# A change to a kernel

A Trainium2 kernel in Tile for eight cores. Each change is traced through the code before it is run; then its result is given, and at the end why.

## The inputs

From the reference program:

~~~python
kernel_name = 'mk_adaln_d1_jaxref_r8_2682d9'
_drawn_inputs = setup_float32
def setup_float32(seed: int=0):
    np.random.seed(seed)
    _w = jnp.asarray
    def _L0_attn_setup():
        import jax, jax.numpy as jnp
        import numpy as np
        DIM_IN, DIM_K, DIM_V, NH = (128, 128, 128, 16)
        DK, DV = (DIM_K // NH, DIM_V // NH)
        key = jax.random.key(0)
        kx, kq, kk, kv = jax.random.split(key, 4)
        x = jax.random.normal(kx, (4, 256, DIM_IN), dtype=jnp.float32)
        Wq = jax.random.normal(kq, (DIM_K, DIM_IN), dtype=jnp.float32) / np.sqrt(DIM_IN)
        Wk = jax.random.normal(kk, (DK, DIM_IN), dtype=jnp.float32) / np.sqrt(DIM_IN)
        Wv = jax.random.normal(kv, (DV, DIM_IN), dtype=jnp.float32) / np.sqrt(DIM_IN)
        return {'x': x, 'Wq': Wq, 'Wk': Wk, 'Wv': Wv}
    _L0_attn_in = _L0_attn_setup()
    def _L0_ffn_setup():
        import jax, jax.numpy as jnp
        import numpy as np
        TOP_K = 2
        key = jax.random.key(0)
        ks = jax.random.split(key, 6)
        B, T, H, E, F = (2, 256, 128, 8, 512)
        s = 0.02
        return {'hidden_states': jax.random.normal(ks[0], (B, T, H), dtype=jnp.float32), 'router_w': jax.random.normal(ks[1], (E, H), dtype=jnp.float32) * s, 'w1': jax.random.normal(ks[2], (E, F, H), dtype=jnp.float32) * s, 'b1': jax.random.normal(ks[3], (E, F), dtype=jnp.float32) * s, 'w2': jax.random.normal(ks[4], (E, H, F), dtype=jnp.float32) * s, 'b2': jax.random.normal(ks[5], (E, H), dtype=jnp.float32) * s}
    _L0_ffn_in = _L0_ffn_setup()
    _L0_c = _w((lambda *s: np.random.randn(*s).astype(np.float32) * 0.05)(8, 128))
    _L0_wmod = _w((lambda *s: np.random.randn(*s).astype(np.float32) * 0.05)(128, 6 * 128) * 128 ** (-0.5))
    _d = {'L0_attn_x': _L0_attn_in['x'], 'L0_attn_Wq': _L0_attn_in['Wq'], 'L0_attn_Wk': _L0_attn_in['Wk'], 'L0_attn_Wv': _L0_attn_in['Wv'], 'L0_ffn_router_w': _L0_ffn_in['router_w'], 'L0_ffn_w1': _L0_ffn_in['w1'], 'L0_ffn_b1': _L0_ffn_in['b1'], 'L0_ffn_w2': _L0_ffn_in['w2'], 'L0_ffn_b2': _L0_ffn_in['b2'], 'L0_c': _L0_c, 'L0_wmod': _L0_wmod}
    _x0 = _d['L0_attn_x']
    _d['L0_attn_x'] = jax.random.normal(jax.random.fold_in(jax.random.key(0), 1), (8, 512, 128), dtype=_x0.dtype)
    del _x0
    return _d
def setup_float32(seed=0):
    import zlib
    import numpy as np
    out = dict(_drawn_inputs(seed))
    spreads = {}
    factors = {'L0_ffn_router_w': 6.366,
     'L0_ffn_w1': 6.052,
     'L0_ffn_b1': 8.0,
     'L0_ffn_w2': 5.951,
     'L0_ffn_b2': 8.0}
    for name, (base, spread) in spreads.items():
        noise = np.random.default_rng([zlib.crc32(name.encode()), seed]).standard_normal(out[name].shape)
        drawn = base * np.exp(spread * noise) if base else spread * noise
        out[name] = jnp.asarray(drawn.astype(out[name].dtype))
    for name, factor in factors.items():
        out[name] = (out[name] * factor).astype(out[name].dtype)
    return out
def setup_inputs():
    return {k: jnp.asarray(v).astype(jnp.bfloat16) for k, v in setup_float32(0).items()}
~~~

## The kernel

This version passes the check below. Parts that the changes do not touch are left out, as marked.

~~~python
import dataclasses
import math
from contextlib import ExitStack, nullcontext
from concourse import mybir
import concourse.bass as bass
from concourse.masks import make_identity
from concourse.replica_groups import get_cc_xor_peer_info
AF = mybir.ActivationFunctionType
ALU = mybir.AluOpType
BF = mybir.dt.bfloat16
F32 = mybir.dt.float32
I32 = mybir.dt.int32
U32 = mybir.dt.uint32
SCALE = 8.0 ** -0.5
EPS = 1e-5
BOUND = 70.0
def input_shard_spec():
    cores = ("core_a", "core_b", "hbm")
    return {"L0_attn_x": (cores, None, None), "L0_c": (cores, None)}
def kernel(tc, ins, outs):
    nc = tc.nc
    out = outs[0]
    with (
        tc.tile_pool(name="const", bufs=1) as cp,
        tc.tile_pool(name="work", bufs=1) as wp,
        tc.tile_pool(name="pp", bufs=6) as pp,
        tc.tile_pool(name="dp", bufs=1, space=bass.MemoryType.DRAM) as dp,
        tc.tile_pool(name="ps_av", bufs=1, space=bass.MemoryType.PSUM) as ps_av,
        tc.tile_pool(name="ps_mm", bufs=1, space=bass.MemoryType.PSUM) as ps_mm,
        tc.tile_pool(name="ps_sc", bufs=3, space=bass.MemoryType.PSUM) as ps_sc,
    ):
        def mm_tile():
            return ps_mm.tile([128, 512], F32, name="mm")
        def av_tile():
            return ps_av.tile([128, 512], F32, name="av")
        def sc_tile():
            return ps_sc.tile([128, 1024], F32, name="sc")
        def body(stack):
            nc.scalar.preload_act_table_set("natural_log_exp_and_others")
            xt = cp.tile([128, 4, 128], BF, name="xt")
            x_d = ins["L0_attn_x"][0]
            nc.sync.dma_start(out=xt[:, 0:2, :], in_=x_d[0:256, :].rearrange("(p t) d -> p t d", t=2))
            c_col = cp.tile([128, 1], BF, name="c_col")
            nc.sync.dma_start(out=c_col[:], in_=ins["L0_c"][0:1, :].rearrange("o p -> p o"))
            wmod = cp.tile([128, 768], BF, name="wmod")
            nc.sync.dma_start(out=wmod[:], in_=ins["L0_wmod"][:, :])
            nc.sync.dma_start(out=xt[:, 2:4, :], in_=x_d[256:512, :].rearrange("(t p) d -> p t d", t=2))
            wk = cp.tile([8, 128], BF, name="wk")
            nc.sync.dma_start(out=wk[:], in_=ins["L0_attn_Wk"][:, :])
            wq = cp.tile([128, 128], BF, name="wq")
            nc.sync.dma_start(out=wq[:], in_=ins["L0_attn_Wq"][:, :])
            wv = cp.tile([8, 128], BF, name="wv")
            nc.sync.dma_start(out=wv[:], in_=ins["L0_attn_Wv"][:, :])
            rw = cp.tile([8, 128], BF, name="rw")
            nc.sync.dma_start(out=rw[:], in_=ins["L0_ffn_router_w"][:, :])
            b2n = cp.tile([8, 128], BF, name="b2n")
            nc.sync.dma_start(out=b2n[:], in_=ins["L0_ffn_b2"][:, :])
            w1t0 = cp.tile([128, 8, 512], BF, name="w1t0")
            w2t0 = cp.tile([128, 4, 8, 128], BF, name="w2t0")
            b1z = cp.tile([128, 8, 512], BF, name="b1z")
            ident = cp.tile([128, 128], BF, name="ident")
            make_identity(nc, ident[:])
            wqT = cp.tile([128, 152], BF, name="wqT")
            nc.gpsimd.memset(wqT[:, 128:152], 0.0)
            wkT = cp.tile([128, 128], BF, name="wkT")
            nc.gpsimd.memset(wkT[:], 0.0)
            vz = cp.tile([128, 4, 48], BF, name="vz")
            nc.gpsimd.memset(vz[:], 0.0)
            nc.gpsimd.memset(vz[:, :, 24:25], 1.0)
            epsc = cp.tile([128, 1], F32, name="epsc")
            nc.gpsimd.memset(epsc[:], EPS)
            identf = cp.tile([128, 128], F32, name="identf")
            nc.gpsimd.tensor_copy(identf[:], ident[:])
            ebase = cp.tile([128, 2], F32, name="ebase")
            nc.gpsimd.memset(ebase[:], math.e)
            mhalf = cp.tile([128, 2], F32, name="mhalf")
            nc.gpsimd.memset(mhalf[:], -0.5)
            iot = cp.tile([128, 8], F32, name="iot")
            nc.gpsimd.iota(iot[:], pattern=[[1, 8]], base=0, channel_multiplier=0, allow_small_or_imprecise_dtypes=True)
            pidx = cp.tile([128, 1], I32, name="pidx")
            nc.gpsimd.iota(pidx[:], pattern=[[1, 1]], base=0, channel_multiplier=1)
            econ = cp.tile([128, 128], F32, name="econ")
            nc.gpsimd.affine_select(econ[:], identf[:], pattern=[[0, 128]], compare_op=ALU.not_equal, fill=-1.0, base=-127, channel_multiplier=1)
            nc.gpsimd.memset(econ[:, 127:128], 0.0)
            onesf = cp.tile([128, 128], F32, name="onesf")
            nc.gpsimd.memset(onesf[:], 1.0)
            xn2f = [wp.tile([128, 2, 128], F32, name=f"xn2f{h}") for h in range(2)]
            wb = [wp.tile([128, 2, 128], BF, name=f"wb{h}") for h in range(2)]
# ... lines 89 to 91 left out
            ones16 = cp.tile([128, 32], BF, name="ones16")
# ... lines 93 to 95 left out
            b2r = cp.tile([128, 128], BF, name="b2r")
# ... lines 97 to 107 left out
            wg16 = cp.tile([128, 2, 128], BF, name="wg16")
# ... lines 109 to 113 left out
            mv = wp.tile([128, 4, 2], F32, name="mv1")
            rs1 = wp.tile([128, 4], F32, name="rs1")
            lnv = wp.tile([128, 4], F32, name="lnv")
            xn = wp.tile([128, 4, 128], BF, name="xn")
            hT = wp.tile([128, 512], BF, name="hT")
            kT = wp.tile([128, 512], BF, name="kT")
            qall = wp.tile([128, 4, 512], BF, name="qall")
            qT = [qall[:, j, :] for j in range(4)]
            def stats(t):
                st = wp.tile([128, 6], F32, name=f"st1{t}")
                nc.vector.bn_stats(st[:], xt[:, t, :])
                return st
            def rstd(a):
                s = slice(2 * a, 2 * a + 2)
                nc.scalar.activation(lnv[:, s], mv[:, s, 1], AF.Ln, bias=epsc[:])
                nc.scalar.activation(rs1[:, s], lnv[:, s], AF.Exp, scale=-0.5)
            def norm(t):
                nc.vector.tensor_scalar(xn[:, t, :], xt[:, t, :], mv[:, t, 0:1], rs1[:, t:t + 1], op0=ALU.subtract, op1=ALU.mult)
            def spin(o, n):
                nc.tensor.matmul(o[:, 0:n], lhsT=warm[:, 0:128], rhs=warm[:, 0:n], start=True, stop=True)
            def proj(o, w, half):
                nc.tensor.matmul(o, lhsT=w, rhs=hT[:, 256 * half:256 * half + 256], start=True, stop=True)
            def wqv(j):
                return wqT[:, 8 * j:8 * j + 128]
            with tc.manual_schedule(engines={mybir.EngineType.DVE}):
                warm = cp.tile([128, 512], BF, name="warm")
                nc.vector.memset(warm[:], 0.0)
                pj = sc_tile()
                for i in range(14):
                    spin(pj[:], 256)
                st = [stats(t) for t in range(2)]
                nc_ = wp.tile([128, 1], F32, name="nc_")
                nc.vector.tensor_scalar(nc_[:], c_col[:], -1.0, 80.0, op0=ALU.mult, op1=ALU.min)
                for t in range(2):
                    nc.vector.bn_aggr(mv[:, t, :], st[t][:])
                ec = wp.tile([128, 1], F32, name="ec")
                nc.scalar.activation(ec[:], nc_[:], AF.Exp)
                rstd(0)
                ec1 = wp.tile([128, 1], F32, name="ec1")
                nc.vector.tensor_scalar(ec1[:], ec[:], 1.0, None, op0=ALU.add)
                rc = wp.tile([128, 1], F32, name="rc")
                nc.vector.reciprocal(rc[:], ec1[:])
                sc = wp.tile([128, 1], BF, name="sc")
                nc.vector.tensor_tensor(sc[:], rc[:], c_col[:], op=ALU.mult)
                for t in range(2):
                    norm(t)
                pm, pw = mm_tile(), av_tile()
                pwb = pw[:].bitcast(BF)
                for i in range(2):
                    nc.tensor.matmul(pm[:, i:i + 1], lhsT=wmod[:, 128 * i:128 * i + 128], rhs=sc[:], start=True, stop=True)
                sa = cp.tile([128, 1], F32, name="sa")
                ca1 = cp.tile([128, 1], F32, name="ca1")
                nc.vector.tensor_scalar(ca1[:], pm[:, 1:2], 1.0, None, op0=ALU.add)
                nc.vector.tensor_copy(sa[:], pm[:, 0:1])
                pt = [sc_tile(), sc_tile()]
                def xpose(a):
                    ptb = pt[a][:].bitcast(BF)
                    for k in range(2):
                        nc.tensor.transpose(ptb[:, 128 * k:128 * k + 128], xn[:, 2 * a + k, :], ident[:])
                def modul(a):
                    ptb = pt[a][:].bitcast(BF)
                    nc.vector.tensor_scalar(hT[:, 256 * a:256 * a + 256], ptb[:, 0:256], ca1[:], sa[:], op0=ALU.mult, op1=ALU.add)
                spin(pt[0][:], 256)
                xpose(0)
                nc.tensor.transpose(pwb[:, 128:136], wk[:], ident[0:8, 0:8])
                nc.tensor.transpose(pwb[:, 0:128], wq[:], ident[:])
                nc.scalar.copy(
                    wkT[:].rearrange("p (g d) -> p g d", g=4)[:, :, 0:8],
                    pwb[:, 128:136].unsqueeze(1).to_broadcast([128, 4, 8]),
                )
                nc.scalar.copy(wqT[:, 0:128], pwb[:, 0:128])
                st = [stats(t) for t in (2, 3)]
                modul(0)
                for t in range(2):
                    nc.vector.bn_aggr(mv[:, 2 + t, :], st[t][:])
                rstd(1)
                pk, pq = mm_tile(), av_tile()
                for i in range(2):
                    spin(pt[1][:], 256)
                proj(pk[:, 0:256], wkT[:], 0)
                proj(pq[:, 0:256], wqv(0), 0)
                for i in range(4):
                    spin(pt[1][:], 256)
                nc.vector.tensor_copy(kT[:, 0:256], pk[:, 0:256])
                nc.scalar.copy(qT[0][:, 0:256], pq[:, 0:256])
                for t in range(2):
                    norm(2 + t)
            pexp = {}
            def scores_mm(u, tl):
                half, j, ktp = u // 8, (u % 8) // 2, u % 2
                return [
                    lambda k=k, g=g: nc.tensor.matmul(
                        tl[g // 2][:, 512 * (g % 2) + 256 * k:512 * (g % 2) + 256 * k + 256],
                        lhsT=kT[32 * g:32 * g + 32, 128 * (2 * ktp + k):128 * (2 * ktp + k) + 128],
                        rhs=qT[j][32 * g:32 * g + 32, 256 * half:256 * half + 256],
                        start=True, stop=True)
                    for k in range(2) for g in range(4)]
            def scores(u):
                tl = [sc_tile(), sc_tile()]
                for f in scores_mm(u, tl):
                    f()
                pexp[u] = [pp.tile([128, 1024], BF, name="p") for _ in range(2)]
                for gp in range(2):
                    nc.scalar.activation(pexp[u][gp][:], tl[gp][:], AF.Exp, scale=SCALE)
            def av_mm(u, pav, ps):
                j, ktp = (u % 8) // 2, u % 2
                a, hh = divmod(j, 2)
                return [
                    lambda kt=kt, g=g: nc.tensor.matmul(
                        pav[32 * g:32 * g + 32, 256 * a:256 * a + 256],
                        lhsT=vz[:, kt, 16 - 16 * hh:48 - 16 * hh],
                        rhs=ps[g // 2][:, 512 * (g % 2) + 256 * (kt % 2):512 * (g % 2) + 256 * (kt % 2) + 256],
                        start=(hh == 0 and kt == 0), stop=(hh == 1 and kt == 3),
                        skip_group_check=True,
                        tile_position=(0, 32 * g))
                    for kt in (2 * ktp, 2 * ktp + 1) for g in range(4)]
            def av(u, pav):
                for f in av_mm(u, pav, pexp.pop(u)):
                    f()
            sqs = [wp.tile([128, 512], BF, name=f"sq{i}") for i in range(2)]
            nmx = wp.tile([128, 2], F32, name="nmx")
            def t_square():
                for i, t in enumerate((qT[0], kT[:])):
                    nc.gpsimd.tensor_tensor(sqs[i][:], t, t, op=ALU.mult)
            def t_norms(o):
                for t in range(4):
                    for i in range(2):
                        nc.tensor.matmul(o[:, 32 * t + 16 * i:32 * t + 16 * i + 16], lhsT=sqs[i][:, 128 * t:128 * t + 128], rhs=ones16[:, 16 * i:16 * i + 16], start=True, stop=True)
            def t_norms_max(o):
                v = o.rearrange("p (t i h) -> p i t h", t=4, i=2)
                for i in range(2):
                    nc.vector.tensor_reduce(nmx[:, i:i + 1], v[:, i, :, :], axis=mybir.AxisListType.XY, op=ALU.max)
            def t_flag():
# ... lines 247 to 251 left out
                top = wp.tile([1, 2], F32, name="top")
                nc.vector.tensor_reduce(top[:].unsqueeze(2), p[0:1, 0:256].rearrange("p (i t) -> p i t", i=2), axis=mybir.AxisListType.X, op=ALU.max)
                qk = wp.tile([1, 1], F32, name="qk")
                nc.vector.tensor_tensor(qk[:], top[:, 0:1], top[:, 1:2], op=ALU.mult)
                unsafe = wp.tile([1, 1], I32, name="unsafe")
# ... lines 257 to 259 left out
            def t_load(unsafe):
                engs = [mybir.EngineType.PE, mybir.EngineType.Activation, mybir.EngineType.DVE]
                flag = nc.values_load(unsafe[0:1, 0:1], engines=engs, min_val=0, max_val=1, skip_runtime_bounds_check_because="it is the result of a comparison")
                return flag
            sT, sV, sA = [tc.alloc_semaphore(n) for n in ("guard_pe", "guard_dve", "guard_act")]
            low = cp.tile([128, 1], F32, name="low")
            one8 = cp.tile([128, 1], F32, name="one8")
            nm = cp.tile([128, 128], BF, name="nm")
            nc.gpsimd.memset(nm[:], 0.0)
            tmod = cp.tile([128, 1], I32, name="tmod")
            nc.gpsimd.iota(tmod[:], pattern=[[1, 1]], base=0, channel_multiplier=1)
            def t_masks():
                nc.vector.tensor_scalar(tmod[:], pidx[:], 31, None, op0=ALU.bitwise_and)
                nc.vector.tensor_scalar(low[:], tmod[:], 8, None, op0=ALU.is_lt)
                nc.vector.tensor_scalar(one8[:], tmod[:], 8, None, op0=ALU.is_equal)
            def guard(flag, pav):
                with tc.If(flag > 0):
                    m = mm_tile()
                    ptb = m[:].bitcast(BF)[:, 0:128]
                    pt = [pp.tile([128, 1024], BF, name="p") for _ in range(2)]
                    rm = wp.tile([128, 4], F32, name="rm")
                    kz = wp.tile([128, 4, 512], BF, name="kz")
                    vw = wp.tile([128, 4, 240], BF, name="vw")
# ... lines 283 to 286 left out
                    def half_(g):
                        return slice(512 * (g % 2), 512 * (g % 2) + 512)
                    with tc.tile_critical(sync_engine=mybir.EngineType.DVE):
# ... lines 290 to 297 left out
                        def score(g, kcol, qcol):
                            for k in range(2):
                                te.matmul(m[:, 256 * k:256 * k + 256], lhsT=kzf[:, bass.ds(kcol + (128 * k + 512 * g), 128)], rhs=qf_[:, bass.ds(qcol, 256)], start=True, stop=True).then_inc(sT, 1)
# ... lines 301 to 314 left out
                        def spread():
                            for g in range(4):
                                ve.tensor_copy(kz[rows[g], g, :], kT[rows[g], :]).then_inc(sV, 1)
# ... lines 318 to 323 left out
                        with ve.Fori(0, 16) as n:
                            for g in range(4):
                                ve.wait_ge(sT, n * 5 + (g + 1))
                                ve.tensor_reduce(rm[:, g:g + 1], m[:], axis=mybir.AxisListType.X, op=ALU.max).then_inc(sV, 1)
                            ve.wait_ge(sV, n * 6 + 12)
                            ve.tensor_scalar(nm[:].rearrange("p (g d) -> p g d", g=4)[:, :, 8:9], rm[:].unsqueeze(2), -1.0, None, op0=ALU.mult).then_inc(sV, 1)
                            ve.wait_ge(sT, n * 5 + 5)
                            q_ = qf_[:, bass.ds(n * 128, 128)]
                            ve.scalar_tensor_tensor(q_, q_, low[:], ptb, op0=ALU.mult, op1=ALU.add).then_inc(sV, 1)
                        ve.wait_ge(sV, 104)
                        ve.tensor_scalar(kT[:], kT[:], one8[:], None, op0=ALU.add).then_inc(sV, 1)
                        ve.wait_ge(sV, 105)
                        spread()
                        with ae.Fori(0, 8) as i:
                            for g in range(4):
                                ae.wait_ge(sT, i * 16 + (82 + 2 * g))
                                ae.activation(pt[g // 2][:, half_(g)], m[:], AF.Exp, scale=SCALE).then_inc(sA, 1)
                        for i in range(2):
                            for g in range(4):
                                ae.wait_ge(sT, 210 + 8 * i + 2 * g)
                                ae.activation(pexp[8 + i][g // 2][:, half_(g)], m[:], AF.Exp, scale=SCALE).then_inc(sA, 1)
            gate16 = cp.tile([128, 2], F32, name="gate16")
            gbc = cp.tile([128, 1], F32, name="gbc")
            cb1 = cp.tile([128, 1], F32, name="cb1")
            sb_ = cp.tile([128, 1], F32, name="sb_")
            qb = cp.tile([128, 128], BF, name="qb")
            qf = cp.tile([128, 128], F32, name="qf")
            dgb = cp.tile([128, 128], F32, name="dgb")
            gbB = cp.tile([128, 128], F32, name="gbB")
            rwT = cp.tile([128, 8], F32, name="rwT")
            rwQ = cp.tile([128, 8], F32, name="rwQ")
            w1T = cp.tile([128, 8, 512], BF, name="w1T")
            w2T = cp.tile([128, 8, 4, 128], BF, name="w2T")
            def t_k1q1():
                p = mm_tile()
                proj(p[:, 0:256], wkT[:], 1)
                pw2 = av_tile()
                nc.tensor.transpose(pw2[:].bitcast(BF)[:, 0:8], wv[:], ident[0:8, 0:8])
                proj(pw2[:, 256:512], wqv(1), 0)
                nc.vector.tensor_copy(kT[:, 256:512], p[:, 0:256])
                nc.vector.tensor_copy(wvT[:], pw2[:].bitcast(BF)[:, 0:8])
                nc.vector.tensor_copy(qT[1][:, 0:256], pw2[:, 256:512])
            wvT = cp.tile([128, 8], BF, name="wvT")
            def t_vq2():
                p = mm_tile()
                spin(p, 256)
                spin(p, 256)
                for kt in range(4):
                    nc.tensor.matmul(p[:, 8 * kt:8 * kt + 8], lhsT=hT[:, 128 * kt:128 * kt + 128], rhs=wvT[:], start=True, stop=True)
                proj(p[:, 256:512], wqv(2), 0)
                nc.vector.tensor_copy(vz[:, :, 16:24], p[:, 0:32].rearrange("p (k d) -> p k d", k=4))
                nc.vector.tensor_copy(qT[2][:, 0:256], p[:, 256:512])
            def t_q3mod():
                p = mm_tile()
                spin(p, 512)
                spin(p, 256)
                proj(p[:, 0:256], wqv(3), 0)
                pb = p[:].bitcast(BF)
                nc.tensor.transpose(pb[:, 512:520], rw[:], ident[0:8, 0:8])
                for a in range(2):
                    nc.tensor.matmul(p[:, 384 + a:385 + a], lhsT=wg16[:, a, :], rhs=sc[:], start=True, stop=True)
                for o, i in ((2, 5), (3, 3), (4, 4)):
                    nc.tensor.matmul(p[:, 384 + o:385 + o], lhsT=wmod[:, 128 * i:128 * i + 128], rhs=sc[:], start=True, stop=True)
                nc.vector.tensor_copy(qT[3][:, 0:256], p[:, 0:256])
                nc.vector.tensor_copy(rwT[:], pb[:, 512:520])
                p = p[:, 384:389]
                md = wp.tile([128, 5], F32, name="md")
                nc.vector.tensor_copy(md[:], p[:, 0:5])
                nc.vector.tensor_scalar(cb1[:], md[:, 4:5], 1.0, None, op0=ALU.add)
                g3 = md[:, 0:3]
                sgn = wp.tile([128, 3], F32, name="sgn")
                nc.vector.tensor_scalar(sgn[:], g3, 0.0, 2.0, op0=ALU.is_ge, op1=ALU.mult)
                ngm = wp.tile([128, 3], F32, name="ngm")
                nc.vector.tensor_scalar(ngm[:], g3, -1.0, 0.25, op0=ALU.mult, op1=ALU.max)
                mag = wp.tile([128, 3], F32, name="mag")
                nc.vector.tensor_tensor(mag[:], g3, ngm[:], op=ALU.max)
                gt = wp.tile([128, 3], F32, name="gt")
                nc.vector.scalar_tensor_tensor(gt[:], sgn[:], -1.0, mag[:], op0=ALU.add, op1=ALU.mult)
                pm8 = wp.tile([128, 1], I32, name="pm8")
                nc.vector.tensor_scalar(pm8[:], pidx[:], 8, None, op0=ALU.bitwise_and)
                msk = wp.tile([128, 1], F32, name="msk")
                nc.vector.tensor_scalar(msk[:], pm8[:], 0, None, op0=ALU.is_equal)
                gm = wp.tile([128, 2], F32, name="gm")
                nc.vector.tensor_scalar(gm[:], gt[:, 0:2], 1.0, msk[:], op0=ALU.subtract, op1=ALU.mult)
                nc.vector.tensor_scalar(gate16[:], gm[:], 1.0, None, op0=ALU.add)
                nc.vector.tensor_copy(gbc[:], gt[:, 2:3])
                nc.vector.tensor_copy(sb_[:], md[:, 3:4])
                nc.vector.tensor_scalar(qf[:], econ[:], cb1[:], None, op0=ALU.mult)
                nc.vector.tensor_copy(qf[:, 127:128], sb_[:])
                nc.vector.tensor_copy(qb[:], qf[:])
                nc.vector.tensor_scalar(dgb[:], identf[:], gbc[:], None, op0=ALU.mult)
            def t_q4(j):
                p = mm_tile()
                spin(p, 512)
                proj(p[:, 0:256], wqv(j), 1)
                proj(p[:, 256:512], wqv(j + 1), 1)
                nc.vector.tensor_copy(qT[j][:, 256:512], p[:, 0:256])
                nc.vector.tensor_copy(qT[j + 1][:, 256:512], p[:, 256:512])
            def t_gbrw():
                p = mm_tile()
                spin(p, 256)
                nc.tensor.matmul(p[:, 0:128], lhsT=onesf[:], rhs=dgb[:], start=True, stop=True)
                nc.tensor.matmul(p[:, 128:136], lhsT=qf[:], rhs=rwT[:], start=True, stop=True)
                t_norms(p[:, 256:384])
                nc.vector.tensor_copy(gbB[:], p[:, 0:128])
                nc.vector.tensor_copy(rwQ[:], p[:, 128:136])
                t_norms_max(p[:, 256:384])
                nc.vector.tensor_tensor(b2r[0:8, :], b2n[:], gbB[0:8, :], op=ALU.mult)
            def t_w2(e):
                nc.gpsimd.tensor_tensor(
                    w2T[:, e, :, :], w2t0[:, :, e, :],
                    gbB[:].unsqueeze(1).to_broadcast([128, 4, 128]), op=ALU.mult)
            def t_w1(e, p=None, c0=0, c1=512, o=0):
                if p is None:
                    p = mm_tile()[:]
                    spin(p, 512)
                nc.tensor.matmul(p[:, o:o + c1 - c0], lhsT=qb[:], rhs=w1t0[:, e, c0:c1], start=True, stop=True)
                return lambda: nc.vector.tensor_tensor(w1T[:, e, c0:c1], p[:, o:o + c1 - c0], b1z[:, e, c0:c1], op=ALU.add)
            accS = [wp.tile([128, 2, 256], BF, name=f"accS{h}") for h in range(2)]
            x1 = [wp.tile([128, 2, 128], F32, name=f"x1{h}") for h in range(2)]
            xTb = [wp.tile([128, 256], BF, name=f"xTb{h}") for h in range(2)]
            xTf = [wp.tile([128, 256], F32, name=f"xTf{h}") for h in range(2)]
            acc = [wp.tile([128, 2, 128], F32, name=f"acc{h}") for h in range(2)]
            wts = [wp.tile([128, 2, 8], F32, name=f"wts{h}") for h in range(2)]
            def post_evac(h, pav, a):
                nc.vector.tensor_scalar(accS[h][:, a, :], pav[:, 256 * a:256 * a + 256], gate16[:, a:a + 1], None, op0=ALU.mult)
            mid = {}
            def post1(h, pt):
# ... lines 452 to 457 left out
                rec = wp.tile([128, 32], F32, name=f"rec{h}")
# ... lines 459 to 461 left out
                at = wp.tile([128, 32, 8], F32, name=f"at{h}")
# ... lines 463 to 467 left out
                mv2 = wp.tile([128, 2, 2], F32, name=f"mv2{h}")
                yield
                sts = [wp.tile([128, 6], F32, name=f"st2{h}{t}") for t in range(2)]
# ... lines 471 to 474 left out
                ve = wp.tile([128, 2], F32, name=f"ve{h}")
                nc.vector.tensor_scalar(ve[:], mv2[:, :, 1], EPS, None, op0=ALU.add)
                rs = wp.tile([128, 2], F32, name=f"rs2{h}")
                nc.gpsimd.tensor_tensor(rs[:], ve[:], mhalf[:], op=ALU.pow)
                mid[h] = mv2, rs
            def post1b(h):
                mv2, rs = mid[h]
                for t in range(2):
                    nc.vector.tensor_scalar(xn2f[h][:, t, 0:127], x1[h][:, t, 0:127], mv2[:, t, 0:1], rs[:, t:t + 1], op0=ALU.subtract, op1=ALU.mult)
            def post2(h, pt):
                for t in range(2):
                    nc.tensor.transpose(pt[:, 128 * t:128 * t + 128], xn2f[h][:, t, :], identf[:])
                yield
                nc.vector.tensor_copy(xTf[h][:], pt[:, 0:256])
                yield
                nc.vector.tensor_copy(xTb[h][:], pt[:, 0:256])
            def post3(h, pt):
# ... lines 492 to 495 left out
                mx = wp.tile([128, 2, 8], F32, name=f"mx{h}")
                ix = wp.tile([128, 2, 8], U32, name=f"ix{h}")
# ... lines 498 to 500 left out
                df = wp.tile([128, 2], F32, name=f"df{h}")
                nc.vector.tensor_tensor(df[:].unsqueeze(2), mx[:, :, 1:2], mx[:, :, 0:1], op=ALU.subtract)
                ixf = wp.tile([128, 2, 8], F32, name=f"ixf{h}")
                nc.vector.tensor_copy(ixf[:].rearrange("p a b -> p (a b)"), ix[:].rearrange("p a b -> p (a b)"))
                tw = wp.tile([128, 2], F32, name=f"tw{h}")
                nc.gpsimd.tensor_tensor(tw[:], ebase[:], df[:], op=ALU.pow)
                mid[h] = ixf, tw
            def post3w(h):
                ixf, tw = mid[h]
                w01 = wp.tile([128, 2, 2], F32, name=f"w01{h}")
                eqs = [wp.tile([128, 2, 8], F32, name=f"eq{h}_{k}") for k in range(2)]
                ws = [wp.tile([128, 2, 8], F32, name=f"wk{h}_{k}") for k in range(2)]
                e1 = wp.tile([128, 2], F32, name=f"e1{h}")
# ... lines 514 to 527 left out
            def run(*gens):
                gens = list(gens)
                while gens:
                    for g in list(gens):
                        try:
                            next(g)
                        except StopIteration:
                            gens.remove(g)
            wbT = [wp.tile([128, 256], BF, name=f"wbT{h}") for h in range(2)]
            def post4(h, pt):
                ptb = pt.bitcast(BF)
                for t in range(2):
                    nc.tensor.transpose(ptb[:, 128 * t:128 * t + 128], wb[h][:, t, :], ident[:])
                yield
                nc.vector.tensor_copy(wbT[h][:], ptb[:, 0:256])
            def post5(h, pt):
                for t in range(2):
                    nc.tensor.matmul(pt[:, 128 * t:128 * t + 128], lhsT=wbT[h][:, 128 * t:128 * t + 128], rhs=b2r[:], start=True, stop=True)
                yield
                for t in range(2):
                    src = acc if (h, t) == (1, 0) else x1
                    nc.vector.tensor_tensor(acc[h][:, t, :], pt[:, 128 * t:128 * t + 128], src[h][:, t, :], op=ALU.add)
            outb = cp.tile([128, 4, 128], BF, name="outb")
# ... lines 551 to 554 left out
            def moe_a(i):
# ... lines 556 to 561 left out
                g_ = pp.tile([128, 1024], BF, name="g", bufs=6)
# ... lines 563 to 568 left out
            def o_tile():
                nb[0] += 1
                return (mm_tile if nb[0] % 2 else av_tile)()[:]
            filler = []
            odd = wp.tile([128, 128], F32, name="odd")
# ... lines 574 to 582 left out
                def stt(k, e, t):
                    dst = outb[:, 2 * h + t, :] if e == 7 else acc[h][:, t, :]
                    src = x1 if e == 0 and (h, t) == (1, 0) else acc
                    if (h, t) == (1, 1) and e % 2:
                        if e == 1:
                            nc.vector.tensor_scalar(odd[:], po[k], wts[h][:, t, e:e + 1], None, op0=ALU.mult)
                        else:
                            nc.vector.scalar_tensor_tensor(odd[:], po[k], wts[h][:, t, e:e + 1], odd[:], op0=ALU.mult, op1=ALU.add)
                        if e == 7:
                            nc.vector.tensor_tensor(dst, acc[h][:, t, :], odd[:], op=ALU.add)
                        return
                    nc.vector.scalar_tensor_tensor(dst, po[k], wts[h][:, t, e:e + 1], src[h][:, t, :], op0=ALU.mult, op1=ALU.add)
# ... lines 595 to 609 left out
            def spun(n):
                p = mm_tile()
                for i in range(n):
                    spin(p, 512)
                return p[:]
            def do_w1(e):
                t_w1(e)()
            def with_w1(n, e, half, f):
                p = spun(n)
                ev = t_w1(e, p, 256 * half, 256 * half + 256, 256)
                f(p)
                ev()
            def post3_0():
                p = spun(1)
                ev = [t_w1(7, p, 0, 256, 256), t_w1(6, p, 256, 384, 128)]
                run(post3(0, p))
                for f in ev:
                    f()
            misc = {
                1: [t_q3mod],
# ... lines 630 to 645 left out
            ev = [cp.tile([128, 8, 256], BF, name="ev0")]
            ev += [dp.tile([8, 128, 128], BF, name=f"ev{k}") for k in (1, 2)]
# ... lines 648 to 651 left out
            def open_cc():
                ccs.append(stack.enter_context(tc.collective(replica_groups=[list(range(8))], shared_outs=[e_[:] for e_ in ev], sems=3)))
# ... lines 654 to 680 left out
            scores(0)
            xpose(1)
            modul(1)
            t_k1q1()
            for u in range(15):
                with tc.manual_schedule(engines={mybir.EngineType.DVE}) if 5 <= u <= 8 or u >= 12 else nullcontext():
                    scores(u + 1)
                    if u == 0:
                        t_vq2()
                    else:
# ... lines 691 to 693 left out
                        av(u - 1, pavs[h])
# ... lines 695 to 736 left out
        with ExitStack() as stack, tc.manual_schedule(engines={mybir.EngineType.PE, mybir.EngineType.Activation, mybir.EngineType.Pool}):
            body(stack)
~~~

## The check

Each version is built for the chip and then run in the instruction-level simulator with its race detector on. The run must end, and the outputs must be finite and agree with the reference within bounds. A version can fail by a data race, a semaphore race, a deadlock, NaN or inf, wrong values, a read of memory that it has not written, or a refusal by the build. The simulator fills memory that was never written with NaN and refuses most reads of bytes that still belong to an earlier tile. Tile gives a tile its slot at its first write; tiles of one tag take their slots in the order in which the code first writes them, while other ready work may be reordered; a deadlock over slots is found when the kernel is built.

## Change 1, to the kernel above

~~~diff
--- before.py
+++ after.py
@@ -36,21 +36,21 @@
         def sc_tile():
             return ps_sc.tile([128, 1024], F32, name="sc")
         def body(stack):
+            c_col = cp.tile([128, 1], BF, name="c_col")
+            nc.scalar.dma_start(out=c_col[:], in_=ins["L0_c"][0:1, :].rearrange("o p -> p o"))
             nc.scalar.preload_act_table_set("natural_log_exp_and_others")
             xt = cp.tile([128, 4, 128], BF, name="xt")
             x_d = ins["L0_attn_x"][0]
             nc.sync.dma_start(out=xt[:, 0:2, :], in_=x_d[0:256, :].rearrange("(p t) d -> p t d", t=2))
-            c_col = cp.tile([128, 1], BF, name="c_col")
-            nc.sync.dma_start(out=c_col[:], in_=ins["L0_c"][0:1, :].rearrange("o p -> p o"))
             wmod = cp.tile([128, 768], BF, name="wmod")
             nc.sync.dma_start(out=wmod[:], in_=ins["L0_wmod"][:, :])
-            nc.sync.dma_start(out=xt[:, 2:4, :], in_=x_d[256:512, :].rearrange("(t p) d -> p t d", t=2))
+            wq = cp.tile([128, 128], BF, name="wq")
+            nc.sync.dma_start(out=wq[:], in_=ins["L0_attn_Wq"][:, :])
             wk = cp.tile([8, 128], BF, name="wk")
             nc.sync.dma_start(out=wk[:], in_=ins["L0_attn_Wk"][:, :])
-            wq = cp.tile([128, 128], BF, name="wq")
-            nc.sync.dma_start(out=wq[:], in_=ins["L0_attn_Wq"][:, :])
             wv = cp.tile([8, 128], BF, name="wv")
             nc.sync.dma_start(out=wv[:], in_=ins["L0_attn_Wv"][:, :])
+            nc.sync.dma_start(out=xt[:, 2:4, :], in_=x_d[256:512, :].rearrange("(t p) d -> p t d", t=2))
             rw = cp.tile([8, 128], BF, name="rw")
             nc.sync.dma_start(out=rw[:], in_=ins["L0_ffn_router_w"][:, :])
             b2n = cp.tile([8, 128], BF, name="b2n")
@@ -123,81 +123,84 @@
                 st = wp.tile([128, 6], F32, name=f"st1{t}")
                 nc.vector.bn_stats(st[:], xt[:, t, :])
                 return st
-            def rstd(a):
-                s = slice(2 * a, 2 * a + 2)
+            def rstd(lo, hi):
+                s = slice(lo, hi)
                 nc.scalar.activation(lnv[:, s], mv[:, s, 1], AF.Ln, bias=epsc[:])
                 nc.scalar.activation(rs1[:, s], lnv[:, s], AF.Exp, scale=-0.5)
             def norm(t):
                 nc.vector.tensor_scalar(xn[:, t, :], xt[:, t, :], mv[:, t, 0:1], rs1[:, t:t + 1], op0=ALU.subtract, op1=ALU.mult)
             def spin(o, n):
                 nc.tensor.matmul(o[:, 0:n], lhsT=warm[:, 0:128], rhs=warm[:, 0:n], start=True, stop=True)
-            def proj(o, w, half):
-                nc.tensor.matmul(o, lhsT=w, rhs=hT[:, 256 * half:256 * half + 256], start=True, stop=True)
+            def proj(o, w, lo, hi):
+                nc.tensor.matmul(o, lhsT=w, rhs=hT[:, lo:hi], start=True, stop=True)
             def wqv(j):
                 return wqT[:, 8 * j:8 * j + 128]
+            def xpose(p, t, k):
+                nc.tensor.transpose(p[:].bitcast(BF)[:, 128 * k:128 * k + 128], xn[:, t, :], ident[:])
+            def modul(p, lo, hi):
+                nc.vector.tensor_scalar(hT[:, lo:hi], p[:].bitcast(BF)[:, 0:hi - lo], ca1[:], sa[:], op0=ALU.mult, op1=ALU.add)
+            sa = cp.tile([128, 1], F32, name="sa")
+            ca1 = cp.tile([128, 1], F32, name="ca1")
+            wvT = cp.tile([128, 8], BF, name="wvT")
+            msk = wp.tile([128, 1], F32, name="msk")
+            pm8 = wp.tile([128, 1], I32, name="pm8")
             with tc.manual_schedule(engines={mybir.EngineType.DVE}):
                 warm = cp.tile([128, 512], BF, name="warm")
                 nc.vector.memset(warm[:], 0.0)
                 pj = sc_tile()
-                for i in range(14):
+                for i in range(13):
                     spin(pj[:], 256)
-                st = [stats(t) for t in range(2)]
+                st0 = stats(0)
                 nc_ = wp.tile([128, 1], F32, name="nc_")
                 nc.vector.tensor_scalar(nc_[:], c_col[:], -1.0, 80.0, op0=ALU.mult, op1=ALU.min)
-                for t in range(2):
-                    nc.vector.bn_aggr(mv[:, t, :], st[t][:])
+                nc.vector.bn_aggr(mv[:, 0, :], st0[:])
                 ec = wp.tile([128, 1], F32, name="ec")
                 nc.scalar.activation(ec[:], nc_[:], AF.Exp)
-                rstd(0)
+                rstd(0, 1)
+                st1_ = stats(1)
                 ec1 = wp.tile([128, 1], F32, name="ec1")
                 nc.vector.tensor_scalar(ec1[:], ec[:], 1.0, None, op0=ALU.add)
+                nc.vector.bn_aggr(mv[:, 1, :], st1_[:])
+                rstd(1, 2)
                 rc = wp.tile([128, 1], F32, name="rc")
                 nc.vector.reciprocal(rc[:], ec1[:])
                 sc = wp.tile([128, 1], BF, name="sc")
                 nc.vector.tensor_tensor(sc[:], rc[:], c_col[:], op=ALU.mult)
-                for t in range(2):
-                    norm(t)
+                norm(0)
                 pm, pw = mm_tile(), av_tile()
                 pwb = pw[:].bitcast(BF)
+                pt = [sc_tile(), sc_tile()]
                 for i in range(2):
                     nc.tensor.matmul(pm[:, i:i + 1], lhsT=wmod[:, 128 * i:128 * i + 128], rhs=sc[:], start=True, stop=True)
-                sa = cp.tile([128, 1], F32, name="sa")
-                ca1 = cp.tile([128, 1], F32, name="ca1")
+                nc.tensor.transpose(pwb[:, 0:128], wq[:], ident[:])
+                nc.tensor.transpose(pwb[:, 128:136], wk[:], ident[0:8, 0:8])
+                nc.tensor.transpose(pwb[:, 136:144], wv[:], ident[0:8, 0:8])
                 nc.vector.tensor_scalar(ca1[:], pm[:, 1:2], 1.0, None, op0=ALU.add)
                 nc.vector.tensor_copy(sa[:], pm[:, 0:1])
-                pt = [sc_tile(), sc_tile()]
-                def xpose(a):
-                    ptb = pt[a][:].bitcast(BF)
-                    for k in range(2):
-                        nc.tensor.transpose(ptb[:, 128 * k:128 * k + 128], xn[:, 2 * a + k, :], ident[:])
-                def modul(a):
-                    ptb = pt[a][:].bitcast(BF)
-                    nc.vector.tensor_scalar(hT[:, 256 * a:256 * a + 256], ptb[:, 0:256], ca1[:], sa[:], op0=ALU.mult, op1=ALU.add)
-                spin(pt[0][:], 256)
-                xpose(0)
-                nc.tensor.transpose(pwb[:, 128:136], wk[:], ident[0:8, 0:8])
-                nc.tensor.transpose(pwb[:, 0:128], wq[:], ident[:])
+                xpose(pt[0], 0, 0)
+                norm(1)
                 nc.scalar.copy(
                     wkT[:].rearrange("p (g d) -> p g d", g=4)[:, :, 0:8],
                     pwb[:, 128:136].unsqueeze(1).to_broadcast([128, 4, 8]),
                 )
                 nc.scalar.copy(wqT[:, 0:128], pwb[:, 0:128])
-                st = [stats(t) for t in (2, 3)]
-                modul(0)
-                for t in range(2):
-                    nc.vector.bn_aggr(mv[:, 2 + t, :], st[t][:])
-                rstd(1)
-                pk, pq = mm_tile(), av_tile()
-                for i in range(2):
-                    spin(pt[1][:], 256)
-                proj(pk[:, 0:256], wkT[:], 0)
-                proj(pq[:, 0:256], wqv(0), 0)
-                for i in range(4):
-                    spin(pt[1][:], 256)
-                nc.vector.tensor_copy(kT[:, 0:256], pk[:, 0:256])
-                nc.scalar.copy(qT[0][:, 0:256], pq[:, 0:256])
-                for t in range(2):
-                    norm(2 + t)
+                xpose(pt[1], 1, 0)
+                modul(pt[0], 0, 128)
+                pq, pk = mm_tile(), av_tile()
+                def kq(t):
+                    lo = 128 * t
+                    proj(pk[:, lo:lo + 128], wkT[:], lo, lo + 128)
+                    for j in range(4):
+                        proj(pq[:, 128 * j:128 * j + 128], wqv(j), lo, lo + 128)
+                def kq_copy(t):
+                    lo = 128 * t
+                    nc.vector.tensor_copy(kT[:, lo:lo + 128], pk[:, lo:lo + 128])
+                    q_ = pq[:].rearrange("p (j q) -> p j q", j=4)
+                    nc.scalar.copy(qall[:, 0:2, lo:lo + 128], q_[:, 0:2, :])
+                    nc.vector.tensor_copy(qall[:, 2:4, lo:lo + 128], q_[:, 2:4, :])
+                kq(0)
+                modul(pt[1], 128, 256)
+                kq_copy(0)
             pexp = {}
             def scores_mm(u, tl):
                 half, j, ktp = u // 8, (u % 8) // 2, u % 2
@@ -208,10 +211,22 @@
                         rhs=qT[j][32 * g:32 * g + 32, 256 * half:256 * half + 256],
                         start=True, stop=True)
                     for k in range(2) for g in range(4)]
+            def mini_scores(u, tl):
+                for j in range(4):
+                    for g in range(4):
+                        c = 512 * (j % 2) + 128 * g
+                        nc.tensor.matmul(
+                            tl[j // 2][:, c:c + 128],
+                            lhsT=kT[32 * g:32 * g + 32, 128 * u[1]:128 * u[1] + 128],
+                            rhs=qT[j][32 * g:32 * g + 32, 128 * u[0]:128 * u[0] + 128],
+                            start=True, stop=True)
             def scores(u):
                 tl = [sc_tile(), sc_tile()]
-                for f in scores_mm(u, tl):
-                    f()
+                if type(u) is tuple:
+                    mini_scores(u, tl)
+                else:
+                    for f in scores_mm(u, tl):
+                        f()
                 pexp[u] = [pp.tile([128, 1024], BF, name="p") for _ in range(2)]
                 for gp in range(2):
                     nc.scalar.activation(pexp[u][gp][:], tl[gp][:], AF.Exp, scale=SCALE)
@@ -227,9 +242,24 @@
                         skip_group_check=True,
                         tile_position=(0, 32 * g))
                     for kt in (2 * ktp, 2 * ktp + 1) for g in range(4)]
+            def mini_av(u, pav, ps):
+                for j in range(4):
+                    a, hh = divmod(j, 2)
+                    for g in range(4):
+                        c = 512 * (j % 2) + 128 * g
+                        nc.tensor.matmul(
+                            pav[32 * g:32 * g + 32, 256 * a + 128 * u[0]:256 * a + 128 * u[0] + 128],
+                            lhsT=vz[:, u[1], 16 - 16 * hh:48 - 16 * hh],
+                            rhs=ps[j // 2][:, c:c + 128],
+                            start=(hh == 0 and u[1] == 0), stop=False,
+                            skip_group_check=True,
+                            tile_position=(0, 32 * g))
             def av(u, pav):
-                for f in av_mm(u, pav, pexp.pop(u)):
-                    f()
+                if type(u) is tuple:
+                    mini_av(u, pav, pexp.pop(u))
+                else:
+                    for f in av_mm(u, pav, pexp.pop(u)):
+                        f()
             sqs = [wp.tile([128, 512], BF, name=f"sq{i}") for i in range(2)]
             nmx = wp.tile([128, 2], F32, name="nmx")
             def t_square():
@@ -354,37 +384,38 @@
             rwQ = cp.tile([128, 8], F32, name="rwQ")
             w1T = cp.tile([128, 8, 512], BF, name="w1T")
             w2T = cp.tile([128, 8, 4, 128], BF, name="w2T")
-            def t_k1q1():
+            def t_v01():
+                for kt in range(2):
+                    nc.tensor.matmul(pk[:, 256 + 8 * kt:264 + 8 * kt], lhsT=hT[:, 128 * kt:128 * kt + 128], rhs=wvT[:], start=True, stop=True)
+                nc.vector.tensor_copy(vz[:, 0:2, 16:24], pk[:, 256:272].rearrange("p (k d) -> p k d", k=2))
+            def t_x23():
+                st = [stats(t) for t in (2, 3)]
+                for t in range(2):
+                    nc.vector.bn_aggr(mv[:, 2 + t, :], st[t][:])
+                rstd(2, 4)
+                for t in range(2):
+                    norm(2 + t)
                 p = mm_tile()
-                proj(p[:, 0:256], wkT[:], 1)
-                pw2 = av_tile()
-                nc.tensor.transpose(pw2[:].bitcast(BF)[:, 0:8], wv[:], ident[0:8, 0:8])
-                proj(pw2[:, 256:512], wqv(1), 0)
-                nc.vector.tensor_copy(kT[:, 256:512], p[:, 0:256])
-                nc.vector.tensor_copy(wvT[:], pw2[:].bitcast(BF)[:, 0:8])
-                nc.vector.tensor_copy(qT[1][:, 0:256], pw2[:, 256:512])
-            wvT = cp.tile([128, 8], BF, name="wvT")
-            def t_vq2():
+                for i in range(2):
+                    spin(p, 512)
+                for k in range(2):
+                    xpose(p, 2 + k, k)
+                modul(p, 256, 512)
+            def t_k23mod():
                 p = mm_tile()
-                spin(p, 256)
-                spin(p, 256)
-                for kt in range(4):
-                    nc.tensor.matmul(p[:, 8 * kt:8 * kt + 8], lhsT=hT[:, 128 * kt:128 * kt + 128], rhs=wvT[:], start=True, stop=True)
-                proj(p[:, 256:512], wqv(2), 0)
-                nc.vector.tensor_copy(vz[:, :, 16:24], p[:, 0:32].rearrange("p (k d) -> p k d", k=4))
-                nc.vector.tensor_copy(qT[2][:, 0:256], p[:, 256:512])
-            def t_q3mod():
-                p = mm_tile()
-                spin(p, 512)
-                spin(p, 256)
-                proj(p[:, 0:256], wqv(3), 0)
+                for i in range(3):
+                    spin(p, 512)
+                proj(p[:, 0:256], wkT[:], 256, 512)
+                for kt in (2, 3):
+                    nc.tensor.matmul(p[:, 464 + 8 * kt:472 + 8 * kt], lhsT=hT[:, 128 * kt:128 * kt + 128], rhs=wvT[:], start=True, stop=True)
                 pb = p[:].bitcast(BF)
                 nc.tensor.transpose(pb[:, 512:520], rw[:], ident[0:8, 0:8])
                 for a in range(2):
                     nc.tensor.matmul(p[:, 384 + a:385 + a], lhsT=wg16[:, a, :], rhs=sc[:], start=True, stop=True)
                 for o, i in ((2, 5), (3, 3), (4, 4)):
                     nc.tensor.matmul(p[:, 384 + o:385 + o], lhsT=wmod[:, 128 * i:128 * i + 128], rhs=sc[:], start=True, stop=True)
-                nc.vector.tensor_copy(qT[3][:, 0:256], p[:, 0:256])
+                nc.vector.tensor_copy(kT[:, 256:512], p[:, 0:256])
+                nc.vector.tensor_copy(vz[:, 2:4, 16:24], p[:, 480:496].rearrange("p (k d) -> p k d", k=2))
                 nc.vector.tensor_copy(rwT[:], pb[:, 512:520])
                 p = p[:, 384:389]
                 md = wp.tile([128, 5], F32, name="md")
@@ -399,9 +430,7 @@
                 nc.vector.tensor_tensor(mag[:], g3, ngm[:], op=ALU.max)
                 gt = wp.tile([128, 3], F32, name="gt")
                 nc.vector.scalar_tensor_tensor(gt[:], sgn[:], -1.0, mag[:], op0=ALU.add, op1=ALU.mult)
-                pm8 = wp.tile([128, 1], I32, name="pm8")
                 nc.vector.tensor_scalar(pm8[:], pidx[:], 8, None, op0=ALU.bitwise_and)
-                msk = wp.tile([128, 1], F32, name="msk")
                 nc.vector.tensor_scalar(msk[:], pm8[:], 0, None, op0=ALU.is_equal)
                 gm = wp.tile([128, 2], F32, name="gm")
                 nc.vector.tensor_scalar(gm[:], gt[:, 0:2], 1.0, msk[:], op0=ALU.subtract, op1=ALU.mult)
@@ -415,8 +444,8 @@
             def t_q4(j):
                 p = mm_tile()
                 spin(p, 512)
-                proj(p[:, 0:256], wqv(j), 1)
-                proj(p[:, 256:512], wqv(j + 1), 1)
+                proj(p[:, 0:256], wqv(j), 256, 512)
+                proj(p[:, 256:512], wqv(j + 1), 256, 512)
                 nc.vector.tensor_copy(qT[j][:, 256:512], p[:, 0:256])
                 nc.vector.tensor_copy(qT[j + 1][:, 256:512], p[:, 256:512])
             def t_gbrw():
@@ -626,7 +655,8 @@
                 for f in ev:
                     f()
             misc = {
-                1: [t_q3mod],
+                0: [t_x23],
+                1: [t_k23mod],
                 2: [lambda: t_q4(0), t_square],
                 3: [lambda: t_q4(2)],
                 4: [t_gbrw, t_masks],
@@ -678,20 +708,22 @@
                     nc.sync.dma_start(out=out[0, rows, :], in_=outb[:, lo, :])
                     nc.sync.dma_start(out=out[1:8, rows, :], in_=ev[i][1:8, :, :])
             flags = []
-            scores(0)
-            xpose(1)
-            modul(1)
-            t_k1q1()
+            seq = [(0, 0), (1, 0), (0, 1), (1, 1), 1, 3, 5, 7] + list(range(8, 16))
+            scores(seq[0])
+            with tc.manual_schedule(engines={mybir.EngineType.DVE}):
+                nc.vector.tensor_copy(wvT[:], pwb[:, 136:144])
+                pq = mm_tile()
+                kq(1)
+                kq_copy(1)
+                t_v01()
             for u in range(15):
                 with tc.manual_schedule(engines={mybir.EngineType.DVE}) if 5 <= u <= 8 or u >= 12 else nullcontext():
-                    scores(u + 1)
-                    if u == 0:
-                        t_vq2()
-                    else:
+                    scores(seq[u + 1])
+                    if u:
                         h = (u - 1) // 8
                         if h not in pavs:
                             pavs[h] = av_tile()[:]
-                        av(u - 1, pavs[h])
+                        av(seq[u - 1], pavs[h])
                     for f in misc.get(u, []):
                         f()
             extra = {
~~~

### Trace

1. Hunks in order.
- Loads: `c_col` moves to the scalar queue; `wq`, `wk`, `wv` now come before `xt[:, 2:4, :]`. Same shapes.
- `rstd(lo, hi)`, `proj(o, w, lo, hi)`, `xpose(p, t, k)`, `modul(p, lo, hi)` are redefined; `sa`, `ca1`, `wvT`, `msk`, `pm8` are created earlier.
- Opening DVE block: tile-by-tile statistics; the wv transpose is added into `pwb[:, 136:144]` (tag `av`); `pq, pk = mm_tile(), av_tile()` with `kq(0)`, `kq_copy(0)`.
- `mini_scores` (sc tiles, `kT`, `qT`) and `mini_av` (the `av` bank, `vz`).
- `t_k1q1`, `t_vq2`, `t_q3mod` give way to `t_v01`, `t_x23`, `t_k23mod`; `t_q4` takes new `proj` arguments.
- `misc[0]`, `misc[1]` and the order `seq`; a second DVE block copies `pwb[:, 136:144]` and runs `kq(1)`.

2. Loads. Every moved tile still has one DMA writer before its first reader in the code. `c_col` is read by `nc_` and `sc`, `wv` by the new transpose; Tile orders these. The scalar queue may issue a plain DMA. Closed.

3. Statistics. `rstd(0, 1)` uses `lnv[:, 0:1]` and `mv[:, 0:1, 1]`, both [128, 1]; `rstd(1, 2)` follows the second `bn_aggr`. `norm(0)` reads `rs1[:, 0:1]`, `norm(1)` reads `rs1[:, 1:2]`. On DVE the order is stats 0, nc_, aggr 0, stats 1, ec1, aggr 1, rc, sc, norm 0; each ACT dependency is met from work already earlier on DVE. Closed by `rstd(1, 2)` standing before `norm(1)`.

4. PSUM space. Tags: `mm` 1 bank, `av` 1 bank, `sc` 3 slots of 2 banks, 8 in all, unchanged. In the opening block `pj`, `pt[0]`, `pt[1]` take the three sc slots. `scores(seq[0])` needs two: `pj` has only matmul accesses, and `pt[0]` ends with `modul(pt[0], 0, 128)`. No later access to `pt` remains, because `t_x23` transposes into its own `mm` tile. Closed.

5. Tag `mm`: `pm` is last read by `tensor_copy(sa[:], pm[:, 0:1])`, which precedes `kq_copy(0)` on DVE. The first `pq` is read by the scalar copy and the DVE copy in `kq_copy(0)`, then `pq = mm_tile()` rebinds the name the closures read, and `kq(1)` writes the second. The order on every engine is consistent.

6. Tag `av`, one slot. Tile `pw` is written by `nc.tensor.transpose(pwb[:, 136:144], wv[:], ident[0:8, 0:8])` and its neighbours. It is read by the two scalar copies, and finally by `nc.vector.tensor_copy(wvT[:], pwb[:, 136:144])`, which stands after `scores(seq[0])`. Tile `pk` is the next tile of that tag and is first written by `proj(pk[:, lo:lo + 128], wkT[:], lo, lo + 128)` in `kq(0)`, well before that last read in the code.

7. Can `pw` be released before `pk` is written? The release of a tile waits on all its accessors, so it waits on the wvT copy. The first matmul of `kq(0)` needs the slot, so it waits on the release. The wvT copy is a DVE instruction inside `with tc.manual_schedule(engines={mybir.EngineType.DVE})`. Earlier in the DVE program, in the opening block of the same kind, stands `nc.vector.tensor_copy(kT[:, lo:lo + 128], pk[:, lo:lo + 128])` of `kq_copy(0)`. That copy reads what the `kq(0)` matmul writes.

8. The resulting circle: the `kq(0)` matmul waits for `pw` to be released; the release waits for the wvT copy; the wvT copy stands behind `kq_copy(0)` in DVE code order; `kq_copy(0)` waits for the `kq(0)` matmul. PE cannot step past, since the outer manual schedule holds PE for all of `body`. ACT offers no way out: its `qall` copy also waits on `kq(0)`. The one escape would be DVE hoisting the wvT copy ahead of work in an earlier manual block; its data is ready once the transpose ends. Both blocks name DVE, and a manual schedule keeps code order, so the hoist is not expected, although the printed lines do not state how two separate blocks relate.

9. Remaining front work: `kq(0)` writes `pk[:, 0:128]` and all four 128-column blocks of `pq`; `kq_copy(0)` covers `qall[:, 0:4, 0:128]`. `kq(1)` writes `pk[:, 128:256]` and `t_v01` writes `pk[:, 256:272]`, with `wvT` produced by the copy in step 6. `vz[:, 0:2, 16:24]` is filled before the first `av`, at u = 1. No unwritten bytes here.

10. `mini_scores` for (0, 0): j = 0..3 go to columns 512·(j%2)+128·g, so all 1024 columns of two tiles are written. The exponentials read both. Then `mini_av` reads `ps[j // 2][:, c:c + 128]` with the same c. The layout agrees. The pieces (0,0), (1,0), (0,1), (1,1) cover key tiles 0 and 1 for 256 queries; units 1, 3, 5, 7 have `ktp` = 1 and add key tiles 2 and 3. Coverage is complete.

11. Accumulation flags in `mini_av`: `start=(hh == 0 and u[1] == 0)`. For (0,0), j = 0 starts columns 0:128, j = 1 adds, j = 2 starts 256:384, j = 3 adds. For (1,0), j = 0 starts 128:256 and j = 2 starts 384:512. On PSUM the Trainium skill states that a starting matmul clears the written bits of its whole 2 KiB bank on the quadrants it writes. Each g writes one quadrant of the one `av` bank. After the j = 2 start of (1,0), bits for 0:128, 128:256 and 256:384 are clear while their partial sums of key tile 0 stand there.

12. Then (0,1), j = 0 has start False on columns 0:128 with clear bits: it overwrites the key-tile-0 sum. The same happens at 256:384, and (1,1) does it at 128:256. Only 384:512 keeps its sum. The old order escaped this: with `u` running 0..7, j = 0 and 1 were complete over all four key tiles before j = 2 started its half. So numerator and the ones column would both lose 128 of 512 keys for three quarters of the columns: finite but wrong values, if the kernel ran.

13. Later pieces, briefly. `t_k23mod`: columns 464+8·kt are 480:496 for kt = 2, 3; `pb[:, 512:520]` is fp32 columns 256:260; 384:389 holds the modulation; 0:256 holds k. These are disjoint, and nothing in that tile accumulates across starts. `t_x23` at u = 0 comes before `t_k23mod` at u = 1, and unit 1 (key tiles 2 and 3) is issued at u = 3, after `kT[:, 256:512]` is written. `t_square` runs at u = 2, also with `qT[0][:, 256:512]` from `t_q4(0)` ahead of it. Closed. The guard is partly left out and its printed lines use `pexp[8 + i]`, keys that still exist.

14. Weighing. Two faults stand. The slot circle over the one `av` buffer is met at the build, before any value is computed, and rests on DVE keeping the code order of its two manual blocks. The cleared bits in `mini_av` would give wrong values on any schedule that reaches them. The forecast is a deadlock over the `av` slot, with wrong values as the outcome if DVE may hoist the wvT copy.

Verdict before the run: it deadlocks (chance of passing: 4 in 100).

### Result

The version failed with a data race.

~~~text
concourse.bass_interp.WorkerRaceCondition: Worker process crashed during simulation: 1 (exit code 1), 2 (exit code 1), 3 (exit code 1), 4 (exit code 1), 5 (exit code 1), 6 (exit code 1), 7 (exit code 1), 8 (exit code 1)
Worker 1 raised bass_rust.PsumBankConflict: PSUM bank conflict (core 0): PE WRITE(sc_314) and the earlier PE WRITE(sc_314) both use PSUM bank 2, partitions 0-31, and nothing orders them: the earlier instruction is PE instruction #52 and engine PE is only synchronized with PE instructions through #50. PSUM collision: two Tensor Engine matmuls from different row tiles (stationary operands at SBUF partitions 0 and 32, tiling mode 32x128) write the same PSUM bank quadrant (partitions 0-127 and 0-127) without ordering. The PE array runs different row tiles of one tiling mode concurrently; on trn2 t [cut]
Prior Instruction I-316 :  PE Matmult wait:S[Activation_88]>=8 out=[dt.float32@sc_314_set:[[1024, 128], [1, 128]]] in=[dt.bfloat16@qall_197_set:[[2048, 32], [1, 128]], dt.bfloat16@kT_196_set:[[512, 32], [1, 128]]] start_tensor_calc=True stop_tensor_calc=True tile_size=(32, 128) tile_position=(0, 0) ldweights=False  layer=timed_kernel
Current Instruction I-317 :  PE Matmult out=[dt.float32@sc_314_set+128:[[1024, 128], [1, 128]]] in=[dt.bfloat16@qall_197_set+65536:[[2048, 32], [1, 128]], dt.bfloat16@kT_196_set+16384:[[512, 32], [1, 128]]] start_tensor_calc=True stop_tensor_calc=True tile_size=(32, 128) tile_position=(32, 0) ldweights=False  layer=timed_kernel
Prior Instruction Traceback:
File "kernel.py", line 770, in kernel
body(stack)
File "kernel.py", line 712, in body
scores(seq[0])
File "kernel.py", line 226, in scores
mini_scores(u, tl)
File "kernel.py", line 218, in mini_scores
nc.tens
~~~

## Trying a fix

The message names PE I-316 and I-317: `mini_scores` matmuls from row tiles 0 and 32 writing columns 0 and 128 of sc_314, both in bank 2; its text is cut. The line `c = 512 * (j % 2) + 128 * g` sets this off: for one j, four values of g share one 512-column fp32 bank. Row tiles run concurrently, and queue order does not separate them. `scores_mm` gives each g its own bank. A repair must do so here, with j choosing 128 columns inside it, and `mini_av` must read that layout. Waits would only serialize the row tiles. Steps 11 and 12 also hold: later starts clear written bits over partial sums, so only the first matmul per quadrant of the shared bank may start.

~~~diff
--- before.py
+++ after.py
@@ -215,7 +215,7 @@
                 for j in range(4):
                     for g in range(4):
-                        c = 512 * (j % 2) + 128 * g
+                        c = 512 * (g % 2) + 128 * j
                         nc.tensor.matmul(
-                            tl[j // 2][:, c:c + 128],
+                            tl[g // 2][:, c:c + 128],
                             lhsT=kT[32 * g:32 * g + 32, 128 * u[1]:128 * u[1] + 128],
                             rhs=qT[j][32 * g:32 * g + 32, 128 * u[0]:128 * u[0] + 128],
@@ -247,10 +247,10 @@
                     a, hh = divmod(j, 2)
                     for g in range(4):
-                        c = 512 * (j % 2) + 128 * g
+                        c = 512 * (g % 2) + 128 * j
                         nc.tensor.matmul(
                             pav[32 * g:32 * g + 32, 256 * a + 128 * u[0]:256 * a + 128 * u[0] + 128],
                             lhsT=vz[:, u[1], 16 - 16 * hh:48 - 16 * hh],
-                            rhs=ps[j // 2][:, c:c + 128],
-                            start=(hh == 0 and u[1] == 0), stop=False,
+                            rhs=ps[g // 2][:, c:c + 128],
+                            start=(j == 0 and u == (0, 0)), stop=False,
                             skip_group_check=True,
                             tile_position=(0, 32 * g))
~~~

Each row tile now keeps one bank, and its four matmuls there share a row tile. All 1024 columns of both tiles remain written. The single start per quadrant clears the bank; first writes elsewhere overwrite and later ones add. No space or count changes. The remaining risk is the left-out evacuation schedule: columns 0:256 are complete only after unit 3, now seventh in the loop's count from zero at `u` = 6. The slot circle did not stop the build. Chance of passing: 80 in 100.

The patched version passed the check.

The run confirms that the build and simulation complete with both hunks in place; no chip ran the patched version. The patch cures the race: `g` now selects the bank and `j` the 128 columns in it, with no wait added and with the change's division into pieces kept. The new `start=` follows from steps 11 and 12, but no run tested it alone. No other printed score layout shows the slip.

## Why change 1 failed

The rule that decides the case comes from the message and from the Trainium skill's PSUM page: different row tiles may not write one bank at once, and software must keep them apart. That page measured error 1004 at 4 or more fp32 columns per matmul, so the hazard is real on the chip for these 128-column writes. Before the change, `tl[g // 2]` with `512 * (g % 2)` in `scores_mm` protected them.

The trace in hindsight. Step 10 missed the fault. It noted "columns 512·(j%2)+128·g, so all 1024 columns of two tiles are written" and "The layout agrees", which are both true, but it tested coverage and never which banks the four row tiles share. The printed `lhsT=kT[32 * g:32 * g + 32` beside `128 * g`, against the bank-per-`g` index in `scores_mm`, showed it.

Step 8, building on the true facts of steps 6 and 7, and step 14 after it, forecast a build deadlock over the `av` slot, which was false. The first run built and reached `scores(seq[0])`, whose inputs come from `kq(0)`. The patched version passed with both DVE blocks and the wvT copy where they were. Step 8 assumed that DVE order binds across two separate manual blocks, having admitted that no line says so. The printed messages do not show the order that Tile chose.

Steps 11 and 12, on `start=` clearing the bank's bits, stand by the skill page. The failing run stopped before any `mini_av`, and the patched version has `start=(j == 0 and u == (0, 0))`, so no run showed the wrong values that they forecast.

To carry over. When small-K matmuls are re-laid in PSUM, list for every pair of one tiling mode that no wait or drain separates, not only consecutive ones, the stationary operand's start partition and the output bank: different row tiles of one tiling mode whose outputs touch the same 32-partition quadrant then need different banks, even where their columns are disjoint.
